# A change to a kernel

A Trainium2 kernel in raw Bass. Each change is traced through the code before it is run; then its result is given, and at the end why.

## The inputs

From the reference program:

~~~python
kernel_name = 'mk_perceiver_d1_seqx_r4_47c91e'
~~~

The reference program's inputs, by name, type and shape:

~~~text
x: float32 [64, 32, 512]
ctx_1024: float32 [64, 257, 256]
L0_xattn_Wq: float32 [512, 2048]
L0_xattn_Wk: float32 [256, 2048]
L0_xattn_Wv: float32 [256, 2048]
L0_xattn_Wo: float32 [2048, 512]
L0_xattn_gq: float32 [128]
L0_xattn_gk: float32 [128]
L0_attn_key: float32 [2, 512, 512]
L0_attn_value: float32 [2, 512, 512]
L0_attn_Wqkv: float32 [1536, 512]
L0_attn_Wproj: float32 [512, 512]
L0_attn_bproj: float32 [512]
L0_ffn_gate_w: float32 [8, 512]
L0_ffn_gate_b: float32 [8]
L0_ffn_bias: float32 [8]
L0_ffn_w1: float32 [8, 352, 512]
L0_ffn_b1: float32 [8, 352]
L0_ffn_w2: float32 [8, 512, 352]
L0_ffn_b2: float32 [8, 512]
~~~

## The kernel

This version passes the check below. Parts that the changes do not touch are left out, as marked.

~~~python
from contextlib import ExitStack
import concourse.bass as bass
from concourse import mybir
F32 = mybir.dt.float32
F32R = mybir.dt.float32r
ALU = mybir.AluOpType
ACT = mybir.ActivationFunctionType
AX_X = mybir.AxisListType.X
P = 128
BANK = 512
EPS = 1e-5
LOWEST = -3.0e38
# ... lines 13 to 26 left out
    def sbuf(self, name, shape, dtype=F32):
        return self.stack.enter_context(self.nc.sbuf_tensor(f"{self.phase}_{name}", shape, dtype))
# ... lines 29 to 33 left out
    def sem(self, name):
        self.sems.append(self.nc.alloc_semaphore(f"{self.phase}_{name}"))
        return self.sems[-1]
def shared_constants(nc, ident, minus_half, eps):
    with ExitStack() as stack:
        mem = Memory(nc, stack, "const")
# ... lines 40 to 49 left out
def queries(nc, x, wq, wk_t, gq, gk, scores_scratch, ident, minus_half, eps):
    B, Q, M = x.shape
    D, H, C = wk_t.shape
    MC, CC, HG = M // P, C // P, H // 4
    BT = P // Q
    T = 2
# ... lines 56 to 62 stand in the diff
        piece = [mem.sbuf(f"piece{i}", [P, H * D]) for i in range(2)]
        gain = mem.sbuf("gain", [P, 3])
        wq_hl = mem.pair("wq", [P, MC, H * D])
        wk_hl = mem.pair("wk", [P, H, C])
        x_in = mem.sbuf("x_in", [P, T, M])
# ... lines 68 to 71 left out
        x_hl = mem.pair("x", [P, MC, W])
        q_sb = mem.sbuf("q_sb", [P, 2, T, 4, D])
        q_sq = mem.sbuf("q_sq", [P, T, 4, D])
# ... lines 75 to 83 left out
        piece_in = [mem.sem(f"piece_in{i}") for i in range(2)]
        gains_in = mem.sem("gains_in")
        gain_made = mem.sem("gain_made")
        wk_scaled = mem.sem("wk_scaled")
        w_hi = mem.sem("w_hi")
        w_lo = mem.sem("w_lo")
        x_loaded = mem.sem("x_loaded")
# ... lines 91 to 94 left out
        x_normed = mem.sem("x_normed")
        xt_ready = mem.sem("xt_ready")
# ... lines 97 to 106 left out
        out_ready = mem.sem("out_ready")
# ... lines 108 to 122 stand in the diff
                block_of(i, False, False)
            block_of(BLOCKS - 1, False, True)
# ... lines 125 to 141 stand in the diff
                    for c in range(CC):
                        sp.dma_start(out_blocks[i, :, :, c, 4 * Q * n:4 * Q * (n + 1)],
# ... lines 144 to 152 stand in the diff
                            store(i - 1, n + HG - 2)
# ... lines 154 to 158 left out
            def norm_stats(dve, i):
                for t in range(T):
                    if t == 0:
                        dve.wait_ge(x_loaded, 16 * (i + 1))
                    dve.bn_stats(stats[:, t, :], x_in[:, t, :]).then_inc(x_stats, 1)
                dve.wait_ge(x_stats, T * (i + 1))
                dve.memset(spare[:, :], 0.0)
                for t in range(T):
                    dve.bn_aggr(moments[:, t, :], stats[:, t, :]).then_inc(x_moments, 1)
            def norm_apply(dve, i):
                for t in range(T):
                    dve.wait_ge(x_root, T * i + t + 1)
                    dve.tensor_scalar(x_norm[:, t, :], x_in[:, t, :], moments[:, t, 0:1], x_rstd[:, t, 1:2],
                                      ALU.subtract, ALU.mult).then_inc(x_normed, 1)
# ... lines 173 to 181 left out
            def _(pe):
                def x_transposes(i):
                    for t in range(T):
                        pe.wait_ge(x_normed, T * i + t + 1)
                        for c in range(MC):
                            done = pe.transpose(ps_xt[t][:, c * P:(c + 1) * P], x_norm[:, t, c * P:(c + 1) * P],
# ... lines 188 to 193 stand in the diff
                        if not (first and n == 0):
                            pe.wait_ge(q_copied, T * (HG * i + n) + t - 1)
                        for c in range(MC):
                            done = three_products(
                                pe, ps_q[t][:, :], [w[:, c, t * P:(t + 1) * P] for w in x_hl],
                                [w[:, c, n * BANK:(n + 1) * BANK] for w in wq_hl], c == 0, c == MC - 1)
                        done.then_inc(q_ready, 1)
                def q_transposes(i, n, first):
                    for t in range(T):
# ... lines 203 to 205 left out
                        for h in range(4):
                            done = pe.transpose(ps_qt[t][:, h * P:(h + 1) * P], q_sb[:, n % 2, t, h, :],
# ... lines 208 to 213 stand in the diff
                            pe.wait_ge(out_by_act if h % 2 == 0 else out_by_dve, 2 * (HG * i + n) + h // 2)
                        for c in range(CC):
                            done = three_products(
                                pe, ps_out[h % 2][:, c * W:(c + 1) * W],
                                [w[:, 4 * n + h, c * P:(c + 1) * P] for w in wk_hl],
# ... lines 219 to 225 stand in the diff
                        if n == HG - 1 and not last:
# ... lines 227 to 231 left out
                        if n >= 2:
# ... lines 233 to 250 stand in the diff
                        if t == 0 and not first:
                            act.wait_ge(q_ready, T * HG * i)
                        act.activation(x_hl[0][:, :, t * P:(t + 1) * P],
                                       ps_xt[t][:, :].rearrange("p (c w) -> p c w", c=MC),
                                       ACT.Copy).then_inc(xt_hi, 1)
                def q_copy(i, n, first):
                    for t in range(T):
# ... lines 258 to 260 left out
                        act.activation(q_sb[:, n % 2, t, :, :],
                                       ps_q[t][:, :].rearrange("p (h d) -> p h d", h=4),
                                       ACT.Copy).then_inc(q_copied, 1)
                def q_high(i, n, first):
                    for t in range(T):
                        act.wait_ge(qt_ready, T * (HG * i + n) + t + 1)
                        if not (first and n < 2):
                            act.wait_ge(out_ready, 4 * (HG * i + n - 2) + 4)
                        act.activation(q_hl[n % 2][0][:, :, t * P:(t + 1) * P],
                                       ps_qt[t][:, :].rearrange("p (h w) -> p h w", h=4),
                                       ACT.Copy).then_inc(qt_hi, 1)
                def read_out(i, n, first):
                    if not (first and n < 2):
                        act.wait_ge(stored[n % 2], 16 * CC * (HG // 2 * i + n // 2))
                    for h in (0, 2):
                        act.wait_ge(out_ready, 4 * (HG * i + n) + h + 1)
                        act.activation(
                            staged[n % 2][:, :, :, h * Q:(h + 1) * Q].rearrange("p b c q -> p c b q"),
                            ps_out[h % 2][:, :].rearrange("p (c b q) -> p c b q", c=CC, q=Q),
                            ACT.Copy).then_inc(out_by_act, 1)
# ... lines 281 to 286 stand in the diff
                        if n >= 1:
                            q_high(i, n - 1, first)
                        elif not first:
                            q_high(i - 1, HG - 1, False)
                        if n >= 2:
# ... lines 292 to 297 stand in the diff
                read_out(BLOCKS - 1, HG - 1, False)
            @block.vector
            def _(dve):
                norm_stats(dve, 0)
# ... lines 302 to 316 stand in the diff
                        dve.wait_ge(xt_hi, T * i + t + 1)
                        dve.tensor_tensor(x_hl[1][:, :, t * P:(t + 1) * P],
                                          ps_xt[t][:, :].rearrange("p (c w) -> p c w", c=MC),
                                          x_hl[0][:, :, t * P:(t + 1) * P].bitcast(F32),
                                          ALU.subtract).then_inc(xt_lo, 1)
                def q_squares(i, n, first):
                    for t in range(T):
# ... lines 324 to 328 left out
                        for h in range(4):
                            done = dve.tensor_tensor_reduce(
                                q_sq[:, t, h, :], q_sb[:, n % 2, t, h, :], q_sb[:, n % 2, t, h, :], 1.0 / D, EPS,
                                ALU.mult, ALU.add, q_var[:, n % 2, t, h:h + 1])
                        done.then_inc(q_summed, 1)
                def q_low(i, n):
                    for t in range(T):
                        dve.wait_ge(qt_hi, T * (HG * i + n) + t + 1)
                        dve.tensor_tensor(q_hl[n % 2][1][:, :, t * P:(t + 1) * P],
                                          ps_qt[t][:, :].rearrange("p (h w) -> p h w", h=4),
                                          q_hl[n % 2][0][:, :, t * P:(t + 1) * P].bitcast(F32),
                                          ALU.subtract).then_inc(qt_lo, 1)
# ... lines 341 to 348 left out
                        ).then_inc(out_by_dve, 1)
# ... lines 350 to 361 stand in the diff
                            q_low(i, n - 1)
                        elif not first:
                            q_low(i - 1, HG - 1)
                        if n >= 2:
# ... lines 366 to 371 stand in the diff
                read_out(BLOCKS - 1, HG - 1, False)
            @block.gpsimd
            def _(pool):
                norm_root(pool, 0)
                def q_norm(i, n):
                    for t in range(T):
                        at = T * (HG * i + n) + t + 1
                        pool.wait_ge(q_summed, at)
                        pool.tensor_tensor(q_rstd[:, n % 2, t, :], q_var[:, n % 2, t, :], minus_half[:, 0:4],
                                           ALU.pow).then_inc(q_root, 1)
                        pool.wait_ge(q_root, at)
                        pool.tensor_tensor(q_sb[:, n % 2, t, :, :], q_sb[:, n % 2, t, :, :],
                                           q_rstd[:, n % 2, t, :].unsqueeze(2).to_broadcast([P, 4, D]),
                                           ALU.mult).then_inc(q_scaled, 1)
# ... lines 386 to 392 stand in the diff
    B, _, CC, SP2 = ctx_t.shape
    ST = 2
    L = ST * P
    S = L + 1
    HD = wk.shape[1]
    C = CC * P
    H = HD // P
    HG = H // 4
    Q = P // 4
# ... lines 402 to 413 stand in the diff
        ctx_t_in = [mem.sbuf(f"ctx_t_in{i}", [P, CC, SP2]) for i in range(2)]
        ctx_t_hl = [mem.pair(f"ctx_t{i}", [P, CC, SP2]) for i in range(2)]
        rows_in = [mem.sbuf(f"rows_in{i}", [P, ST, C]) for i in range(2)]
        row_in = [mem.sbuf(f"row_in{i}", [LAST, C]) for i in range(2)]
        rows_hl = mem.pair("rows", [P, ST, C])
        row_parts = mem.sbuf("row_parts", [LAST, C], F32R)
        q_in = [mem.sbuf(f"q_in{i}", [P, CC, H * Q]) for i in range(2)]
        q_hl = mem.pair("q", [P, CC, H * Q])
        k_sq = [mem.sbuf(f"k_sq{i}", [P, BANK]) for i in range(2)]
# ... lines 423 to 444 left out
        spare2 = mem.sbuf("spare2", [P, 1])
# ... lines 446 to 452 stand in the diff
        last_loaded = mem.sem("last_loaded")
        last_hi = mem.sem("last_hi")
        last_lo = mem.sem("last_lo")
# ... lines 456 to 503 left out
        with nc.Block() as block:
            @block.sync
            def _(sp):
# ... lines 507 to 510 left out
                def load_rows(i, k):
# ... lines 512 to 517 left out
                    sp.dma_start(row_in[k % 2][0:LAST:Q, :],
                                 ctx_last[b].to_broadcast([3, C])).then_inc(rows_loaded[k % 2], 16)
# ... lines 520 to 525 left out
                def store(i, k):
# ... lines 527 to 539 stand in the diff
                def one(i, k):
# ... lines 541 to 549 left out
                store(B // 2 - 1, 1)
                for s in stored:
                    sp.wait_ge(s, 16 * B // 2)
            @block.tensor
            def _(pe):
# ... lines 555 to 578 left out
                def one(i, k):
# ... lines 580 to 616 left out
                    for c in range(CC):
                        for t in range(ST):
                            three_products(pe, ps_turn[c][:, :], [w[:, t, c * P:(c + 1) * P] for w in rows_hl],
# ... lines 620 to 628 stand in the diff
                pe.wait_ge(spread_made, 1)
# ... lines 630 to 637 left out
            def _(act):
                def square(g, place, first):
# ... lines 640 to 642 left out
                    act.activation(k_sq[place][:, :], ps_keys[place][:, :], ACT.Square,
                                   scale=float(P) ** -0.5).then_inc(keys_squared, 1)
# ... lines 645 to 652 left out
                def one(i, k):
# ... lines 654 to 675 left out
                    for t in range(ST):
                        act.wait_ge(probs_turned, 3 * (2 * i + k) + t + 1)
                        act.activation(probs_hl[0][:, t, :], ps_turn[t][:, :], ACT.Copy).then_inc(probs_hi, 1)
                    act.wait_ge(probs_turned, 3 * (2 * i + k) + 3)
                    act.activation(prob_parts[:, :], ps_scores[0][0:LAST, :], ACT.Copy).then_inc(probs_hi, 1)
                    squares(i, k + 1, range(5, UNITS))
                    if within(i, k - 2):
                        act.wait_ge(stored[k % 2], 16 * i)
# ... lines 684 to 692 stand in the diff
                turned_high(0, P)
                act.wait_ge(last_turned, 1)
                act.activation(last_factor[:, :, :], ps_turn[0][:, :].rearrange("p (g b) -> p g b", g=HG),
                               ACT.Copy).then_inc(last_kept, 1)
                by_pairs(act, one, 1)
            @block.vector
            def _(dve):
# ... lines 700 to 702 left out
                def sums(i, k, units):
                    if within(i, k):
                        for u in units:
                            if u % KN == 0:
                                dve.wait_ge(keys_var, ST * (2 * i + k - 1) + u // KN + 2)
                            dve.wait_ge(keys_squared, unit(i, k, u) + 1)
                            at = u % KN * 4
                            sum_heads(k_ms[:, u // KN, at:at + 4], u % 2)
# ... lines 711 to 732 left out
                def q_high(i, k):
                    dve.wait_ge(q_loaded[k % 2], 16 * (i + k // 2 + 1))
                    dve.tensor_copy(q_hl[0][:, :, :], q_in[k % 2][:, :, :]).then_inc(q_hi, 1)
                def ctx_t_high(i, k):
                    dve.wait_ge(ctx_t_loaded[k % 2], 16 * (i + k // 2 + 1))
                    dve.tensor_copy(ctx_t_hl[k % 2][0][:, :, :], ctx_t_in[k % 2][:, :, :]).then_inc(ctx_t_hi, 1)
# ... lines 739 to 742 left out
                def one(i, k):
# ... lines 744 to 749 left out
                    if within(i, k + 1):
                        q_high(i, k + 1)
                    if within(i, k + 2):
                        ctx_t_high(i, k + 2)
# ... lines 754 to 764 left out
                    for t in range(ST):
                        dve.wait_ge(probs_hi, 3 * b + t + 1)
                        dve.tensor_tensor(probs_hl[1][:, t, :], ps_turn[t][:, :],
                                          probs_hl[0][:, t, :].bitcast(F32), ALU.subtract).then_inc(probs_lo, 1)
                    dve.wait_ge(probs_hi, 3 * b + 3)
# ... lines 770 to 788 stand in the diff
                for u in range(UNITS):
                    dve.wait_ge(keys_squared, unit(0, 0, u) + 1)
                    sum_heads(k_ms[:, u // KN, u % KN * 4:u % KN * 4 + 4], u % 2)
# ... lines 792 to 794 left out
            def _(pool):
                def q_low(i, k):
                    pool.wait_ge(q_hi, 2 * i + k + 1)
                    pool.tensor_tensor(q_hl[1][:, :, :], q_in[k % 2][:, :, :], q_hl[0][:, :, :].bitcast(F32),
                                       ALU.subtract).then_inc(q_lo, 1)
                def ctx_t_low(i, k):
                    pool.wait_ge(ctx_t_hi, 2 * i + k + 1)
                    pool.tensor_tensor(ctx_t_hl[k % 2][1][:, :, :], ctx_t_in[k % 2][:, :, :],
                                       ctx_t_hl[k % 2][0][:, :, :].bitcast(F32), ALU.subtract).then_inc(ctx_t_lo, 1)
                def rows_low(i, k):
                    pool.wait_ge(rows_hi, 2 * (2 * i + k) + 2)
                    pool.tensor_tensor(rows_hl[1][:, :, :], rows_in[k % 2][:, :, :], rows_hl[0][:, :, :].bitcast(F32),
                                       ALU.subtract).then_inc(rows_lo, 1)
# ... lines 808 to 829 left out
                pool.memset(last_in[:, :, :], 0.0).then_inc(padded, 1)
                for r in row_in:
                    pool.memset(r[:, :], 0.0).then_inc(padded, 1)
                pool.memset(zeros[:, :], 0.0).then_inc(padded, 1)
                pool.memset(spread_f32[:, :, :], 0.0).then_inc(spread_filled, 1)
                for part in range(2):
                    pool.wait_ge(spread_filled, part + 1)
                    view = spread_f32[:, :, :].rearrange("p g (h q) -> p (g h) q", h=4)
# ... lines 838 to 846 stand in the diff
                pool.tensor_tensor(last_var[:, :], last_ms[:, :], eps[:, 0:1].to_broadcast([P, H]),
# ... lines 848 to 855 left out
def project_values(nc, x, wv, wo, values_scratch, x_res):
    B, Q, M = x.shape
    _, _, CC, H, _ = values_scratch.shape
    D = wv.shape[1] // H
    HG = H // 4
    BT = P // Q
    T = 2
    W = T * P
    BLOCKS = B // (T * BT)
# ... lines 865 to 871 stand in the diff
        piece = [mem.sbuf(f"piece{i}", [P, 4 * BANK]) for i in range(2)]
        wv_hl = mem.pair("wv", [P, CC, H * D])
        wo_hl = mem.pair("wo", [P, H, M])
# ... lines 875 to 877 left out
        x_in = mem.sbuf("x_in", [P, T, M])
        ps_o = mem.banks("ps_o", 4)
        ps_y = mem.banks("ps_y", T)
        piece_in = [mem.sem(f"piece_in{i}") for i in range(2)]
        w_hi = mem.sem("w_hi")
        w_lo = mem.sem("w_lo")
        u_loaded = [mem.sem(f"u_loaded{i}") for i in range(2)]
        x_loaded = mem.sem("x_loaded")
# ... lines 886 to 888 left out
        o_hi = mem.sem("o_hi")
# ... lines 890 to 898 stand in the diff
                block_of(i)
            for i in range(BLOCKS - peel_last, BLOCKS):
                block_of(i)
        def after(i, n, steps):
            return not isinstance(i, int) or HG * i + n >= steps
        with nc.Block() as block:
            @block.sync
            def _(sp):
                def load(i, n):
                    if after(i, n, 2):
                        sp.wait_ge(u_lo, HG * i + n - 1)
                    for c in range(CC):
                        sp.dma_start(u_in[n % 2][:, :, c, :],
                                     in_blocks[i + n // HG, :, :, c, 4 * Q * (n % HG):4 * Q * (n % HG + 1)]
                                     ).then_inc(u_loaded[n % 2], 16)
# ... lines 914 to 929 stand in the diff
                        sp.wait_ge(y_added, T * i)
                    sp.dma_start(x_in[:, :, :], x_blocks[i]).then_inc(x_loaded, 16)
                    for n in range(HG):
                        if not (isinstance(i, int) and i == LAST and n >= HG - 2):
                            load(i, n + 2)
                each_block(sp, block_of)
# ... lines 936 to 941 stand in the diff
                        if h % 2 == 0 and after(i, n, 2):
                            pe.wait_ge(o_lo, 2 * (HG * i + n - 2) + h // 2 + 1)
                        for c in range(CC):
                            done = three_products(
                                pe, bank[:, h % 2 * W:(h % 2 + 1) * W],
                                [w[:, c, (4 * n + h) * D:(4 * n + h + 1) * D] for w in wv_hl],
                                [w[:, :, c, h * Q:(h + 1) * Q] for w in u_hl], c == 0, c == CC - 1)
                        if h % 2:
                            done.then_inc(o_ready, 1)
# ... lines 951 to 957 stand in the diff
                        for h in range(4):
                            done = three_products(
                                pe, ps_y[t][:, :], [w[:, h, t * P:(t + 1) * P] for w in o_hl[n % 2]],
# ... lines 961 to 967 stand in the diff
                        if n >= 1:
# ... lines 969 to 981 stand in the diff
                        act.wait_ge(o_ready, 2 * (HG * i + n))
                    act.activation(u_hl[0][:, :, :, :], u_in[n % 2][:, :, :, :], ACT.Copy).then_inc(u_hi, 1)
                def o_high(i, n):
                    for j in range(2):
                        act.wait_ge(o_ready, 2 * (HG * i + n) + j + 1)
# ... lines 987 to 1008 stand in the diff
                    dve.tensor_tensor(u_hl[1][:, :, :, :], u_in[n % 2][:, :, :, :],
                                      u_hl[0][:, :, :, :].bitcast(F32), ALU.subtract).then_inc(u_lo, 1)
                def o_low(i, n):
                    for j in range(2):
                        dve.wait_ge(o_hi, 2 * (HG * i + n) + j + 1)
                        dve.tensor_tensor(o_hl[n % 2][1][:, 2 * j:2 * j + 2, :],
                                          ps_o[n % 2 * 2 + j][:, :].rearrange("p (h w) -> p h w", h=2),
                                          o_hl[n % 2][0][:, 2 * j:2 * j + 2, :].bitcast(F32),
                                          ALU.subtract).then_inc(o_lo, 1)
                def add(i):
                    dve.wait_ge(x_loaded, 16 * (i + 1))
                    for t in range(T):
                        dve.wait_ge(y_ready, T * i + t + 1)
# ... lines 1022 to 1039 stand in the diff
    M, _ = wqkv_t.shape
    MC = M // P
    D, BT = 32, 4
    Q = P // BT
    H = M // D
    HG = H // 4
    T = 4
# ... lines 1047 to 1049 left out
    with ExitStack() as stack:
        mem = Memory(nc, stack, "s")
        piece = [mem.sbuf(f"piece{i}", [P, 3 * M]) for i in range(2)]
        w_hl = mem.pair("w", [P, MC, 3 * M])
# ... lines 1054 to 1073 left out
        piece_in = [mem.sem(f"piece_in{i}") for i in range(2)]
        w_hi = mem.sem("w_hi")
        w_lo = mem.sem("w_lo")
# ... lines 1077 to 1081 left out
        x_normed = mem.sem("x_normed")
        xt_ready = mem.sem("xt_ready")
# ... lines 1084 to 1110 left out
        with nc.Block() as block:
# ... lines 1112 to 1173 left out
            def _(act):
# ... lines 1175 to 1177 left out
                def block_of(i):
# ... lines 1179 to 1183 left out
                    for u in range(0, UNITS, 2):
                        act.wait_ge(qkv_ready, UNITS * i + u + 1)
                        dst = qk_t[:, u, :] if u < 2 * HG else v_sb[:, u - 2 * HG, :]
# ... lines 1187 to 1224 left out
            def _(dve):
# ... lines 1226 to 1232 left out
                def block_of(i):
# ... lines 1234 to 1250 left out
                    for u in range(1, UNITS, 2):
                        dve.wait_ge(qkv_ready, UNITS * i + u + 1)
                        dst = qk_t[:, u, :] if u < 2 * HG else v_sb[:, u - 2 * HG, :]
                        dve.tensor_copy(dst, ps_b[:, u % 4, :]).then_inc(qkv_by_dve, 1)
                    for t in range(T):
                        at = T * i + t + 1
# ... lines 1257 to 1299 left out
def project_and_route(nc, wproj_t, bproj, gate_t, gate_b, bias, x_res, mixed, x_hl, logits, ident, minus_half, eps):
    M = wproj_t.shape[0]
    MC = M // P
# ... lines 1303 to 1305 left out
    with ExitStack() as stack:
        mem = Memory(nc, stack, "p")
        piece = mem.sbuf("piece", [P, MC, M])
# ... lines 1309 to 1324 left out
        w_hi = mem.sem("w_hi")
        w_lo = mem.sem("w_lo")
# ... lines 1327 to 1335 left out
        x_normed = mem.sem("x_normed")
        xt_ready = mem.sem("xt_ready")
# ... lines 1338 to 1509 left out
def gate(nc, logits, gates):
    _, T, E = logits.shape
    with ExitStack() as stack:
        mem = Memory(nc, stack, "g")
# ... lines 1514 to 1530 left out
        with nc.Block() as block:
# ... lines 1532 to 1540 left out
            def _(dve):
                dve.wait_ge(ranked, E)
                scores = logits
                for i in range(2):
                    at = 6 * i
# ... lines 1546 to 1583 left out
def experts(nc, w1_t, b1_t, w2_t, b2, x_res, x_hl, gates, room, out):
    E, M, F = w1_t.shape
    MC = M // P
# ... lines 1587 to 1589 left out
    T = 4
# ... lines 1591 to 1597 left out
        mem = Memory(nc, stack, "e")
# ... lines 1599 to 1614 left out
        w_hi = mem.sem("w_hi")
        w_lo = mem.sem("w_lo")
# ... lines 1617 to 1640 left out
                def load(i, k):
                    if within(i, k - 1):
                        sp.wait_ge(w_lo, 2 * (2 * i + k))
                    e = 2 * i + k
                    sp.dma_start(w1_in[:, :, :], w1_t[e].rearrange("(c p) f -> p c f", p=P)).then_inc(loaded, 16)
                    sp.dma_start(w2_in[:, 0:FC - 1, :],
                                 w2_t[e, 0:(FC - 1) * P].rearrange("(c p) m -> p c m", p=P)).then_inc(loaded, 16)
                    sp.dma_start(w2_in[0:REST, FC - 1, :], w2_t[e, (FC - 1) * P:F]).then_inc(loaded, 16)
                    sp.dma_start(w2_in[REST:REST + 1, FC - 1, :], b2[e]).then_inc(loaded, 16)
# ... lines 1650 to 1780 left out
def perceiver_layer(nc, a, out):
    B, Q, M = a["x"].shape
    C = a["wk"].shape[0]
    H = a["wk_t"].shape[1]
# ... lines 1785 to 1789 left out
        mem = Memory(nc, stack, "all")
# ... lines 1791 to 1809 left out
def kernel(**inputs):
# ... lines 1811 to 1814 left out
    B, Q, M = g["x"].shape
    _, S, C = g["ctx_1024"].shape
    D = g["xattn_gq"].shape[0]
    H = g["xattn_Wk"].shape[1] // D
    E, F, _ = g["ffn_w1"].shape
# ... lines 1820 to 1844 left out
~~~

## The check

Each version is built for the chip and then run in the instruction-level simulator with its race detector on. The run must end, and the outputs must be finite and agree with the reference within bounds. A version can fail by a data race, a semaphore race, a deadlock, NaN or inf, wrong values, a read of memory that it has not written, or a refusal by the build. The simulator fills memory that was never written with NaN and refuses most reads of bytes that still belong to an earlier tile. The race detector takes semaphore waits and drains, with what follows from them, as order. Queue order serves between TensorE's matmuls and transposes, except in the row-tile case below; on another engine it does not order a compute instruction's write after an earlier compute instruction's read, whatever the distance. It also counts as data races, when nothing orders them, two engines on one PSUM bank and 32-partition quadrant, reads included; two matmuls from different row tiles of one tiling mode into one bank and quadrant; and two Pool instructions in which different Q7 cores both read or both write the same 16 partitions, the cores being counted from each operand's start partition. A wait on an engine's compute instruction covers its earlier compute instructions. Most reads of SBUF or PSUM bytes last written under another tensor's name are refused, padding included.

## Change 1, to the kernel above

~~~diff
--- before.py
+++ after.py
@@ -56,7 +56,7 @@
     W = T * P
     BLOCKS = B // (T * BT)
     x_blocks = x.rearrange("(i t b) q m -> i (b q) t m", t=T, b=BT)
-    wq_rows = wq.rearrange("(c p) n -> c p n", p=P)
+    wq_rows = wq.rearrange("(c p) n -> p c n", p=P)
     out_blocks = scores_scratch.rearrange("(i b) p c h q -> i p b c (h q)", b=T * BT)
     with ExitStack() as stack:
         mem = Memory(nc, stack, "q")
@@ -108,15 +108,26 @@
         out_by_act = mem.sem("out_by_act")
         out_by_dve = mem.sem("out_by_dve")
         stored = [mem.sem(f"stored{i}") for i in range(2)]
-        WQ_PIECES, WK_PIECES = MC, H * C // (H * D)
-        PIECES = WQ_PIECES + WK_PIECES
         wk_flat = wk_t.rearrange("d h c -> d (h c)")
         wk_hl_flat = [w[:, :, :].rearrange("p h c -> p (h c)") for w in wk_hl]
+        PW = H * D
+        WK_PIECES = H * C // PW
+        pieces = [("wq", n) for n in range(HG - 1)] + [("wk", 0), ("wq", HG - 1)]
+        pieces += [("wk", n) for n in range(1, WK_PIECES)]
+        PIECES = len(pieces)
+        SPLIT_BEFORE = {0: (0, 1), 1: (2,), 2: (3,), 3: (4,)}
+        SPLIT_AFTER = range(5, PIECES)
+        def scaled_before(k):
+            return sum(kind == "wk" for kind, _ in pieces[:k + 1])
         def half_of_piece(k, which):
-            if k < WQ_PIECES:
-                return wq_hl[which][:, k, :]
-            at = (k - WQ_PIECES) * H * D
-            return wk_hl_flat[which][:, at:at + H * D]
+            kind, n = pieces[k]
+            if kind == "wq":
+                return wq_hl[which][:, :, n * BANK:(n + 1) * BANK]
+            return wk_hl_flat[which][:, n * PW:(n + 1) * PW]
+        def raw_piece(k):
+            if pieces[k][0] == "wq":
+                return piece[k % 2][:, :].rearrange("p (c n) -> p c n", c=MC)
+            return piece[k % 2][:, :]
         def each_block(eng, block_of):
             block_of(0, True, False)
             with eng.Fori(1, BLOCKS - 1) as i:
@@ -125,17 +136,20 @@
         with nc.Block() as block:
             @block.sync
             def _(sp):
+                def load_x(i):
+                    sp.wait_ge(x_normed, T * i)
+                    sp.dma_start(x_in[:, :, :], x_blocks[i]).then_inc(x_loaded, 16)
                 sp.dma_start(x_in[:, :, :], x_blocks[0]).then_inc(x_loaded, 16)
                 sp.dma_start(gain[:, 0:1], gq.rearrange("(d a) -> d a", a=1)).then_inc(gains_in, 16)
                 sp.dma_start(gain[:, 1:2], gk.rearrange("(d a) -> d a", a=1)).then_inc(gains_in, 16)
                 for k in range(PIECES):
                     if k >= 2:
                         sp.wait_ge(w_lo, k - 1)
-                    if k < WQ_PIECES:
-                        src = wq_rows[k]
-                    else:
-                        src = wk_flat[:, (k - WQ_PIECES) * H * D:(k - WQ_PIECES + 1) * H * D]
-                    sp.dma_start(piece[k % 2][:, :], src).then_inc(piece_in[k % 2], 16)
+                    kind, n = pieces[k]
+                    src = wq_rows[:, :, n * BANK:(n + 1) * BANK] if kind == "wq" else wk_flat[:, n * PW:(n + 1) * PW]
+                    sp.dma_start(raw_piece(k), src).then_inc(piece_in[k % 2], 16)
+                    if k == 1:
+                        load_x(1)
                 def store(i, n):
                     sp.wait_ge(out_by_act, 2 * (HG * i + n) + 2)
                     sp.wait_ge(out_by_dve, 2 * (HG * i + n) + 2)
@@ -144,9 +158,8 @@
                                      staged[n % 2][:, :, c, :]).then_inc(stored[n % 2], 16)
                 def block_of(i, first, last):
                     for n in range(HG):
-                        if n == 0 and not last:
-                            sp.wait_ge(x_normed, T * (i + 1))
-                            sp.dma_start(x_in[:, :, :], x_blocks[i + 1]).then_inc(x_loaded, 16)
+                        if n == 0 and not first and not last:
+                            load_x(i + 1)
                         if n >= 2:
                             store(i, n - 2)
                         elif not first:
@@ -188,6 +201,8 @@
                                                 ident[:, :])
                         done.then_inc(xt_ready, 1)
                 def project(i, n, first):
+                    if first:
+                        pe.wait_ge(w_lo, pieces.index(("wq", n)) + 1)
                     for t in range(T):
                         if n == 0:
                             pe.wait_ge(xt_lo, T * (i + 1))
@@ -208,6 +223,8 @@
                                                 ident[:, :])
                         done.then_inc(qt_ready, 1)
                 def through_wk(i, n, first):
+                    if first and n == 0:
+                        pe.wait_ge(w_lo, pieces.index(("wk", 0)) + 1)
                     pe.wait_ge(qt_lo, T * (HG * i + n) + T)
                     for h in range(4):
                         if not (first and n == 0 and h < 2):
@@ -219,7 +236,6 @@
                                 [w[:, h, :] for w in q_hl[n % 2]], True, True)
                         done.then_inc(out_ready, 1)
                 x_transposes(0)
-                pe.wait_ge(w_lo, PIECES)
                 def block_of(i, first, last):
                     for n in range(HG):
                         project(i, n, first)
@@ -233,18 +249,20 @@
                             through_wk(i, n - 2, first)
                         elif not first:
                             through_wk(i - 1, n + HG - 2, False)
+                    if first:
+                        pe.wait_ge(w_lo, PIECES)
                 each_block(pe, block_of)
                 q_transposes(BLOCKS - 1, HG - 1, False)
                 through_wk(BLOCKS - 1, HG - 2, False)
                 through_wk(BLOCKS - 1, HG - 1, False)
             @block.scalar
             def _(act):
-                for k in range(PIECES):
-                    if k < WQ_PIECES:
+                def split_high(k):
+                    if pieces[k][0] == "wq":
                         act.wait_ge(piece_in[k % 2], 16 * (k // 2 + 1))
                     else:
-                        act.wait_ge(wk_scaled, k - WQ_PIECES + 1)
-                    act.activation(half_of_piece(k, 0), piece[k % 2][:, :], ACT.Copy).then_inc(w_hi, 1)
+                        act.wait_ge(wk_scaled, scaled_before(k))
+                    act.activation(half_of_piece(k, 0), raw_piece(k), ACT.Copy).then_inc(w_hi, 1)
                 def x_high(i, first):
                     for t in range(T):
                         act.wait_ge(xt_ready, T * i + t + 1)
@@ -281,6 +299,9 @@
                 x_high(0, True)
                 def block_of(i, first, last):
                     for n in range(HG):
+                        if first:
+                            for k in SPLIT_BEFORE[n]:
+                                split_high(k)
                         q_copy(i, n, first)
                         if n == HG - 1 and not last:
                             x_high(i + 1, False)
@@ -292,6 +313,9 @@
                             read_out(i, n - 2, first)
                         elif not first:
                             read_out(i - 1, n + HG - 2, False)
+                    if first:
+                        for k in SPLIT_AFTER:
+                            split_high(k)
                 each_block(act, block_of)
                 q_high(BLOCKS - 1, HG - 1, False)
                 read_out(BLOCKS - 1, HG - 2, False)
@@ -302,15 +326,14 @@
                 norm_apply(dve, 0)
                 dve.wait_ge(gains_in, 32)
                 dve.tensor_tensor(gain[:, 2:3], gain[:, 0:1], gain[:, 1:2], ALU.mult).then_inc(gain_made, 1)
-                for k in range(PIECES):
-                    if k == WQ_PIECES:
+                def split_low(k):
+                    if pieces[k][0] == "wk":
                         dve.wait_ge(gain_made, 1)
-                    if k >= WQ_PIECES:
                         dve.wait_ge(piece_in[k % 2], 16 * (k // 2 + 1))
-                        dve.tensor_scalar(piece[k % 2][:, :], piece[k % 2][:, :], gain[:, 2:3], float(D) ** -0.5,
+                        dve.tensor_scalar(raw_piece(k), raw_piece(k), gain[:, 2:3], float(D) ** -0.5,
                                           ALU.mult, ALU.mult).then_inc(wk_scaled, 1)
                     dve.wait_ge(w_hi, k + 1)
-                    dve.tensor_tensor(half_of_piece(k, 1), piece[k % 2][:, :], half_of_piece(k, 0).bitcast(F32),
+                    dve.tensor_tensor(half_of_piece(k, 1), raw_piece(k), half_of_piece(k, 0).bitcast(F32),
                                       ALU.subtract).then_inc(w_lo, 1)
                 def x_low(i):
                     for t in range(T):
@@ -350,12 +373,10 @@
                 x_low(0)
                 def block_of(i, first, last):
                     for n in range(HG):
+                        if first:
+                            for k in SPLIT_BEFORE[n]:
+                                split_low(k)
                         q_squares(i, n, first)
-                        if n == 1 and not last:
-                            norm_stats(dve, i + 1)
-                        if n == 2 and not last:
-                            dve.wait_ge(xt_ready, T * (i + 1))
-                            norm_apply(dve, i + 1)
                         if n == HG - 1 and not last:
                             x_low(i + 1)
                         if n >= 1:
@@ -366,6 +387,14 @@
                             read_out(i, n - 2, first)
                         elif not first:
                             read_out(i - 1, n + HG - 2, False)
+                        if n == 0 and not last:
+                            norm_stats(dve, i + 1)
+                        if n == 1 and not last:
+                            dve.wait_ge(xt_ready, T * (i + 1))
+                            norm_apply(dve, i + 1)
+                    if first:
+                        for k in SPLIT_AFTER:
+                            split_low(k)
                 each_block(dve, block_of)
                 q_low(BLOCKS - 1, HG - 1)
                 read_out(BLOCKS - 1, HG - 2, False)
@@ -386,7 +415,7 @@
                 def block_of(i, first, last):
                     for n in range(HG):
                         q_norm(i, n)
-                        if n == 1 and not last:
+                        if n == 0 and not last:
                             norm_root(pool, i + 1)
                 each_block(pool, block_of)
 def attend(nc, ctx_t, ctx_rows, ctx_last, last_t, wk, scores_scratch, values_scratch, ident, minus_half, eps):
@@ -402,12 +431,12 @@
     KN = HD // BANK
     UNITS = ST * KN
     LAST = 2 * Q + 1
-    wk_rows = wk.rearrange("(c p) n -> c p n", p=P)
+    wk_rows = wk.rearrange("(c p) (j n) -> j p c n", p=P, n=BANK)
     def within(i, k):
         return not isinstance(i, int) or 0 <= 2 * i + k < B
     with ExitStack() as stack:
         mem = Memory(nc, stack, "a")
-        piece = [mem.sbuf(f"piece{i}", [P, HD]) for i in range(CC)]
+        piece = [mem.sbuf(f"piece{i}", [P, CC, BANK]) for i in range(KN)]
         wk_hl = mem.pair("wk", [P, CC, HD])
         last_in = mem.sbuf("last_in", [P, CC, P])
         last_hl = mem.pair("last", [P, CC, P])
@@ -446,7 +475,7 @@
         ps_scores = mem.banks("ps_scores", HG)
         ps_keys = mem.banks("ps_keys", 2)
         ps_turn = mem.banks("ps_turn", 2)
-        piece_in = [mem.sem(f"piece_in{i}") for i in range(CC)]
+        piece_in = [mem.sem(f"piece_in{i}") for i in range(KN)]
         wk_hi = mem.sem("wk_hi")
         wk_lo = mem.sem("wk_lo")
         padded = mem.sem("padded")
@@ -527,13 +556,15 @@
                     sp.wait_ge(out_copied, CC * (2 * i + k + 1))
                     sp.dma_start(values_scratch[2 * i + k].rearrange("p c h q -> p c (h q)"),
                                  out_sb[k % 2][:, :, :]).then_inc(stored[k % 2], 16)
-                for c in range(CC):
-                    sp.dma_start(piece[c][:, :], wk_rows[c]).then_inc(piece_in[c], 16)
+                sp.dma_start(piece[0][:, :, :], wk_rows[0]).then_inc(piece_in[0], 16)
+                sp.wait_ge(padded, 1)
+                sp.dma_start(last_in[:, :, 0:B], last_t.rearrange("(c p) b -> p c b", p=P)).then_inc(last_loaded, 16)
+                for n in range(1, KN):
+                    sp.dma_start(piece[n][:, :, :], wk_rows[n]).then_inc(piece_in[n], 16)
                 load_ctx_t(0, 0)
                 load_ctx_t(0, 1)
                 load_q(0, 0)
                 sp.wait_ge(padded, 3)
-                sp.dma_start(last_in[:, :, 0:B], last_t.rearrange("(c p) b -> p c b", p=P)).then_inc(last_loaded, 16)
                 load_rows(0, 0)
                 load_q(0, 1)
                 load_ctx_t(0, 2)
@@ -620,9 +651,9 @@
                                            [w[:, t, :] for w in probs_hl], t == 0, False)
                         pe.matmul(ps_turn[c][:, :], row_parts[:, c * P:(c + 1) * P], prob_parts[:, :],
                                   start=False, stop=True).then_inc(out_ready, 1)
-                pe.wait_ge(wk_lo, CC)
                 pe.wait_ge(last_lo, 1)
                 for n in range(KN):
+                    pe.wait_ge(wk_lo, n + 1)
                     last_keys(n)
                 keys(0, 0, range(UNITS))
                 turn_factors(0, [last_rstd[:, :]])
@@ -684,9 +715,10 @@
                     for c in range(CC):
                         act.wait_ge(out_ready, CC * (2 * i + k) + c + 1)
                         act.activation(out_sb[k % 2][:, c, :], ps_turn[c][:, :], ACT.Copy).then_inc(out_copied, 1)
-                for c in range(CC):
-                    act.wait_ge(piece_in[c], 16)
-                    act.activation(wk_hl[0][:, c, :], piece[c][:, :], ACT.Copy).then_inc(wk_hi, 1)
+                for n in range(KN):
+                    act.wait_ge(piece_in[n], 16)
+                    act.activation(wk_hl[0][:, :, n * BANK:(n + 1) * BANK], piece[n][:, :, :],
+                                   ACT.Copy).then_inc(wk_hi, 1)
                 for n in range(KN):
                     square(n, n % 2, n < 2)
                 squares(0, 0, range(UNITS))
@@ -770,19 +802,23 @@
                     dve.tensor_tensor(prob_parts[2 * Q:LAST, :], ps_scores[0][2 * Q:LAST, :],
                                       prob_parts[2 * Q:LAST, :].bitcast(F32), ALU.subtract).then_inc(probs_lo, 1)
                     sums(i, k + 1, range(5, UNITS))
+                dve.wait_ge(last_loaded, 16)
+                dve.tensor_copy(last_hl[0][:, :, :], last_in[:, :, :]).then_inc(last_hi, 1)
+                dve.wait_ge(last_hi, 1)
+                dve.tensor_tensor(last_hl[1][:, :, :], last_in[:, :, :], last_hl[0][:, :, :].bitcast(F32),
+                                  ALU.subtract).then_inc(last_lo, 1)
+                for n in range(KN):
+                    dve.wait_ge(wk_hi, n + 1)
+                    dve.tensor_tensor(wk_hl[1][:, :, n * BANK:(n + 1) * BANK], piece[n][:, :, :],
+                                      wk_hl[0][:, :, n * BANK:(n + 1) * BANK].bitcast(F32),
+                                      ALU.subtract).then_inc(wk_lo, 1)
+                ctx_t_high(0, 0)
+                ctx_t_high(0, 1)
+                q_high(0, 0)
                 dve.wait_ge(padded, 4)
                 dve.tensor_copy(turned_parts[:, :], zeros[:, :])
                 dve.wait_ge(spread_filled, 3)
                 dve.tensor_copy(spread[:, :, :], spread_f32[:, :, :]).then_inc(spread_made, 1)
-                ctx_t_high(0, 0)
-                ctx_t_high(0, 1)
-                q_high(0, 0)
-                dve.wait_ge(last_loaded, 16)
-                dve.tensor_copy(last_hl[0][:, :, :], last_in[:, :, :]).then_inc(last_hi, 1)
-                for c in range(CC):
-                    dve.wait_ge(wk_hi, c + 1)
-                    dve.tensor_tensor(wk_hl[1][:, c, :], piece[c][:, :], wk_hl[0][:, c, :].bitcast(F32),
-                                      ALU.subtract).then_inc(wk_lo, 1)
                 for n in range(KN):
                     dve.wait_ge(keys_squared, n + 1)
                     sum_heads(last_ms[:, 4 * n:4 * n + 4], n % 2)
@@ -838,9 +874,6 @@
                     pool.affine_select(out=view, in_=view, compare_op=ALU.not_equal, fill=1.0, base=part * Q,
                                        pattern=[[1, H], [0, Q]], channel_multiplier=-1).then_inc(spread_filled, 1)
                 ctx_t_low(0, 0)
-                pool.wait_ge(last_hi, 1)
-                pool.tensor_tensor(last_hl[1][:, :, :], last_in[:, :, :], last_hl[0][:, :, :].bitcast(F32),
-                                   ALU.subtract).then_inc(last_lo, 1)
                 ctx_t_low(0, 1)
                 q_low(0, 0)
                 pool.wait_ge(keys_summed, KN)
@@ -865,7 +898,7 @@
     LAST = BLOCKS - 1
     x_blocks = x.rearrange("(i t b) q m -> i (b q) t m", t=T, b=BT)
     in_blocks = values_scratch.rearrange("(i b) p c h q -> i p b c (h q)", b=T * BT)
-    wv_rows = wv.rearrange("(c p) n -> c p n", p=P)
+    wv_groups = wv.rearrange("(c p) (g n) -> g p c n", p=P, n=BANK)
     wo_groups = wo.rearrange("(g h d) m -> g d h m", h=4, d=D)
     with ExitStack() as stack:
         mem = Memory(nc, stack, "v")
@@ -890,9 +923,18 @@
         o_lo = mem.sem("o_lo")
         y_ready = mem.sem("y_ready")
         y_added = mem.sem("y_added")
-        PIECES = CC + HG
-        halves = [[w[:, c, :] for w in wv_hl] for c in range(CC)] + [
-            [w[:, 4 * g:4 * g + 4, :].rearrange("p h m -> p (h m)") for w in wo_hl] for g in range(HG)]
+        pieces = [("wv", 0), ("wv", 1)] + [(kind, g + 2 * (kind == "wv")) for g in range(HG)
+                                           for kind in ("wo", "wv") if g + 2 * (kind == "wv") < HG]
+        PIECES = len(pieces)
+        SPLIT_BEFORE = {0: (0,), 1: (1, 2, 3), 2: (4, 5), 3: (6,)}
+        SPLIT_AFTER = (7,)
+        def raw_piece(k):
+            if pieces[k][0] == "wv":
+                return piece[k % 2][:, 0:CC * BANK].rearrange("p (c n) -> p c n", c=CC)
+            return piece[k % 2][:, :].rearrange("p (h m) -> p h m", h=4)
+        def half_of_piece(k, which):
+            kind, g = pieces[k]
+            return wv_hl[which][:, :, g * BANK:(g + 1) * BANK] if kind == "wv" else wo_hl[which][:, 4 * g:4 * g + 4, :]
         def each_block(eng, block_of, peel_last=1):
             block_of(0)
             with eng.Fori(1, BLOCKS - peel_last) as i:
@@ -914,16 +956,14 @@
                 def load_piece(k):
                     if k >= 2:
                         sp.wait_ge(w_lo, k - 1)
-                    if k < CC:
-                        dst, src = piece[k % 2][:, :], wv_rows[k]
-                    else:
-                        dst, src = piece[k % 2][:, :].rearrange("p (h m) -> p h m", h=4), wo_groups[k - CC]
-                    sp.dma_start(dst, src).then_inc(piece_in[k % 2], 16)
-                for k in range(CC):
+                    kind, g = pieces[k]
+                    sp.dma_start(raw_piece(k), (wv_groups if kind == "wv" else wo_groups)[g]
+                                 ).then_inc(piece_in[k % 2], 16)
+                load(0, 0)
+                for k in range(2):
                     load_piece(k)
-                load(0, 0)
                 load(0, 1)
-                for k in range(CC, PIECES):
+                for k in range(2, PIECES):
                     load_piece(k)
                 def block_of(i):
                     if after(i, 0, 1):
@@ -936,6 +976,8 @@
             @block.tensor
             def _(pe):
                 def through_wv(i, n):
+                    if isinstance(i, int) and i == 0:
+                        pe.wait_ge(w_lo, pieces.index(("wv", n)) + 1)
                     pe.wait_ge(u_lo, HG * i + n + 1)
                     for h in range(4):
                         bank = ps_o[n % 2 * 2 + h // 2]
@@ -951,7 +993,7 @@
                 def through_wo(i, n):
                     pe.wait_ge(o_lo, 2 * (HG * i + n) + 2)
                     if isinstance(i, int) and i == 0:
-                        pe.wait_ge(w_lo, CC + n + 1)
+                        pe.wait_ge(w_lo, pieces.index(("wo", n)) + 1)
                     for t in range(T):
                         if n == 0 and after(i, n, 1):
                             pe.wait_ge(y_added, T * (i - 1) + t + 1)
@@ -961,7 +1003,6 @@
                                 [w[:, 4 * n + h, :] for w in wo_hl], n == 0 and h == 0, n == HG - 1 and h == 3)
                         if n == HG - 1:
                             done.then_inc(y_ready, 1)
-                pe.wait_ge(w_lo, CC)
                 def block_of(i):
                     for n in range(HG):
                         through_wv(i, n)
@@ -969,13 +1010,15 @@
                             through_wo(i, n - 1)
                         elif after(i, n, 1):
                             through_wo(i - 1, HG - 1)
+                    if isinstance(i, int) and i == 0:
+                        pe.wait_ge(w_lo, PIECES)
                 each_block(pe, block_of)
                 through_wo(LAST, HG - 1)
             @block.scalar
             def _(act):
                 def piece_high(k):
                     act.wait_ge(piece_in[k % 2], 16 * (k // 2 + 1))
-                    act.activation(halves[k][0], piece[k % 2][:, :], ACT.Copy).then_inc(w_hi, 1)
+                    act.activation(half_of_piece(k, 0), raw_piece(k), ACT.Copy).then_inc(w_hi, 1)
                 def u_high(i, n):
                     act.wait_ge(u_loaded[n % 2], 16 * CC * (HG // 2 * i + n // 2 + 1))
                     if after(i, n, 1):
@@ -987,22 +1030,25 @@
                         act.activation(o_hl[n % 2][0][:, 2 * j:2 * j + 2, :],
                                        ps_o[n % 2 * 2 + j][:, :].rearrange("p (h w) -> p h w", h=2),
                                        ACT.Copy).then_inc(o_hi, 1)
-                for k in range(CC):
-                    piece_high(k)
                 u_high(0, 0)
-                for k in range(CC, PIECES):
-                    piece_high(k)
                 def block_of(i):
+                    first = isinstance(i, int) and i == 0
                     for n in range(HG):
+                        if first:
+                            for k in SPLIT_BEFORE[n]:
+                                piece_high(k)
                         o_high(i, n)
                         if not (isinstance(i, int) and i == LAST and n == HG - 1):
                             u_high(i, n + 1)
+                    if first:
+                        for k in SPLIT_AFTER:
+                            piece_high(k)
                 each_block(act, block_of)
             @block.vector
             def _(dve):
                 def piece_low(k):
                     dve.wait_ge(w_hi, k + 1)
-                    dve.tensor_tensor(halves[k][1], piece[k % 2][:, :], halves[k][0].bitcast(F32),
+                    dve.tensor_tensor(half_of_piece(k, 1), raw_piece(k), half_of_piece(k, 0).bitcast(F32),
                                       ALU.subtract).then_inc(w_lo, 1)
                 def u_low(i, n):
                     dve.wait_ge(u_hi, HG * i + n + 1)
@@ -1022,18 +1068,21 @@
                         dve.tensor_tensor(x_res[:, bass.ds(T * i + t, 1), :],
                                           ps_y[t][:, :].unsqueeze(1), x_in[:, t:t + 1, :],
                                           ALU.add).then_inc(y_added, 1)
-                for k in range(CC):
-                    piece_low(k)
                 u_low(0, 0)
-                for k in range(CC, PIECES):
-                    piece_low(k)
                 def block_of(i):
+                    first = isinstance(i, int) and i == 0
                     for n in range(HG):
+                        if first:
+                            for k in SPLIT_BEFORE[n]:
+                                piece_low(k)
                         o_low(i, n)
                         if not (isinstance(i, int) and i == LAST and n == HG - 1):
                             u_low(i, n + 1)
                         if n == 0 and after(i, n, 1):
                             add(i - 1)
+                    if first:
+                        for k in SPLIT_AFTER:
+                            piece_low(k)
                 each_block(dve, block_of)
                 add(LAST)
 def self_attend(nc, wqkv_t, x_res, mixed, ident, minus_half, eps):
~~~

### Trace

1. Hunks in order.
 - queries: `wq_rows` becomes "p c n". The list `pieces` and `raw_piece` are new and the body of `half_of_piece` changes, on `piece[0..1]`, `wq_hl`, `wk_hl`.
 - queries SP: `load_x(1)` follows piece 1; block 0 no longer loads x.
 - queries PE: `w_lo` waits go per piece. ACT and DVE: splits move into block 0. `norm_stats`, `norm_apply` and `norm_root` come one n earlier.
 - attend: `piece` becomes KN tiles [P, CC, BANK] with KN semaphores. `last_in` loads after `padded` 1. The low half of `last` moves from Pool to DVE. PE waits `wk_lo` per n.
 - project_values: pieces of wv and wo interleave through two slots; splits move into block 0 on ACT and DVE; SP loads and PE waits are reordered.

2. Sizes. `SPLIT_BEFORE` is indexed by n for every n in `range(HG)` and has keys 0 to 3. In project_values `SPLIT_AFTER = (7,)` needs eight pieces, which is 2·HG, so HG = 4 and H = 16. `piece` of [P, 4 * BANK] viewed as h=4 gives M = 512, MC = 4. `ps_out` holds CC·W = CC·256 in one 512 bank, so CC = 2. With D = 128, PW = 2048 and WK_PIECES = 16·256/2048 = 2. The queries pieces are wq0, wq1, wq2, wk0, wq3, wk1. A wq piece is 4·512 = 2048 elements, exactly one slot.

3. Queries, slot reuse: can piece k overwrite k−2 too early? SP waits `w_lo` k−1, reached when `split_low(k-2)` finishes. That low half waited `w_hi` k−1, so ACT's read is over too. For wk, DVE scales in place after `piece_in`, ACT waits `scaled_before(3)` = 1 and `scaled_before(5)` = 2, and DVE waits `w_hi` before subtracting. Ordered on both slots.

4. Queries, PE coverage: does any product read an unsplit weight? `project(0, n)` waits `w_lo` 1, 2, 3, 5. `through_wk(0,0)` waits 4, and wk0 holds heads 0 to 7, which serve n = 0 and 1. Heads 8 to 15 are read from block 1 on, after `pe.wait_ge(w_lo, PIECES)`. All reads are covered.

5. Queries, can the splits lock up? SP issues piece 5 after `w_lo` 4, which DVE gives at its n = 2 split. Stores come after that, but `read_out` in block 0 touches only n = 0 and 1, where `if not (first and n < 2)` skips the `stored` wait. Piece 4 needs `w_lo` 3, given at n = 1 on PE-independent splits. `x_in` for block 1 needs only `x_normed` 2, given before any split. No circle here.

6. Queries, moved norms. In block i `norm_stats(i+1)` waits `x_loaded` 16·(i+2); its DMA came after SP saw `x_normed` T·(i+1). Thus the reads of `x_in`, `moments` and `x_rstd` by `norm_apply(i)` precede the new writes. `norm_root(i+1)` on Pool follows `q_norm(i,0)`, whose `q_summed` comes from DVE's `q_squares(i,0)`, ahead of `norm_stats`. `norm_apply(i+1)` at n = 1 waits `xt_ready` T·(i+1), so the transposes of block i are done with `x_norm`. The last trip, i = BLOCKS−2 in the loop, loads BLOCKS−1; the last block loads nothing. Counts agree.

7. Attend, `last_in`: is `padded` 1 the right memset? The first `padded` increment shown is `pool.memset(last_in[:, :, :], 0.0)`, and the row memsets give 2 and 3 later on the same engine. `load_rows(0, 0)` still follows `padded` 3. DVE's low half waits `last_hi` before reading its own high half, as the Trainium skill's VectorE page requires for a read after write on that engine. `last_lo` still reaches 1 for PE.

8. Attend, weights: piece n is split into columns n·512 to (n+1)·512 of both halves, and PE waits `wk_lo` n+1 before `last_keys(n)`. The body of `last_keys` is left out. `piece` stays 16 KiB per partition: 4·2·512·4 bytes against 2·2048·4. DVE's later `padded` 4 and `spread_filled` 3 come from Pool lines ahead of `ctx_t_low(0, 0)`, so moving DVE's `ctx_t_high` ahead makes no cycle.

9. project_values, piece order: wv0, wv1, wo0, wv2, wo1, wv3, wo2, wo3. ACT and DVE split 0 at n = 0; 1, 2, 3 at n = 1; 4, 5 at n = 2; 6 at n = 3; 7 after. PE's waits for wv are 1, 2, 4, 6 and for wo 3, 5, 7, 8, which match this order.

10. project_values, SP by hand: `load(0, 0)`, pieces 0 and 1, `load(0, 1)`, then `for k in range(2, PIECES)`. The waits for k = 2..7 are `w_lo` 1, 2, 3, 4, 5, 6. Only after piece 7 does `block_of(0)` run, whose `load(i, n + 2)` at n = 0 is the issue of `load(0, 2)`. Question: does anything before `w_lo` 6 need `load(0, 2)`?

11. ACT by hand: `u_high(0,0)` waits `u_loaded[0]` 16·2·1 = 32, met. At n = 0: `piece_high(0)`, `o_high(0,0)`, `u_high(0,1)` on `u_loaded[1]` 32, met by `load(0, 1)`. At n = 1: `piece_high(1)`, `(2)`, `(3)`, then `o_high(0,1)`, then `u_high(0, 2)`. That last waits `u_loaded[0]` for 16·2·(0 + 1 + 1) = 64. Only `load(0, 0)` has been issued on that semaphore, so it stands at 32.

12. At that point `w_hi` is 4 (pieces 0 to 3), so DVE can bring `w_lo` to 4 at most. SP has issued piece 5 (wait 4) and stands at piece 6 on `sp.wait_ge(w_lo, 5)`. `w_lo` 5 needs `piece_high(4)`, which ACT runs at n = 2, behind `u_high(0, 2)`. `u_high(0, 2)` needs `load(0, 2)`, which SP issues behind pieces 6 and 7. The circle is closed: SP waits for ACT and ACT waits for SP.

13. Is there another source? `u_loaded` is incremented only in `load`, in the printed lines, and `after(0, 2, 2)` adds a wait rather than an early issue. The former version split all pieces before its blocks, so SP never held `load(0, 2)` behind an in-block split. DVE stops too, at `u_low(0, 2)` on `u_hi` 3; PE stops at `through_wv(0, 2)` for `u_lo` 3.

14. Weighing: queries and attend trace clean in the printed lines. The circle in project_values depends on no timing and happens on every schedule in its first block. The forecast is that the run stops there, with SP on `w_lo` 5 and ACT on `u_loaded[0]` 64.

Verdict before the run: it deadlocks (chance of passing: 3 in 100).

### Result

The version deadlocked.

~~~text
DeadlockException: Deadlock detected!
simulate(): machine quiescent with 16 timeline(s) still parked — deadlock:
  core 0 I-4296: parked on SemWait { wait: SyncWait { sync_type: semaphore, id: 103, ant_name: Some("v_w_lo"), wait_mode: sem_ge_imm, wait_value: Some(5), wait_reg: None }, receive_overhead_ns: 0 }
  core 0 I-4475: parked on SemWait { wait: SyncWait { sync_type: semaphore, id: 108, ant_name: Some("v_u_lo"), wait_mode: sem_ge_imm, wait_value: Some(3), wait_reg: None }, receive_overhead_ns: 12 }
  core 0 I-5116: parked on SemWait { wait: SyncWait { sync_type: semaphore, id: 104, ant_name: Some("v_u_loaded0"), wait_mode: sem_ge_imm, wait_value: Some(64), wait_reg: None }, receive_overhead_ns: 4 }
  core 0 I-5273: parked on SemWait { wait: SyncWait { sync_type: semaphore, id: 107, ant_name: Some("v_u_hi"), wait_mode: sem_ge_imm, wait_value: Some(3), wait_reg: None }, receive_overhead_ns: 7 }
[cut]
~~~

## Trying a fix

Steps 10 to 12 found this circle. I-4296 is SP, parked on `v_w_lo` 5 before piece 6; I-5116 is ACT, on `v_u_loaded0` 64; `v_u_lo` 3 and `v_u_hi` 3 follow. The repair must issue `load(0, 2)` before piece 6.

~~~diff
--- before.py
+++ after.py
@@ -964,5 +964,5 @@
                     load_piece(k)
                 load(0, 1)
-                for k in range(2, PIECES):
+                for k in range(2, 4):
                     load_piece(k)
                 def block_of(i):
@@ -973,4 +973,7 @@
                         if not (isinstance(i, int) and i == LAST and n >= HG - 2):
                             load(i, n + 2)
+                        if isinstance(i, int) and i == 0:
+                            for k in range(2 * n + 4, min(2 * n + 6, PIECES)):
+                                load_piece(k)
                 each_block(sp, block_of)
             @block.tensor
~~~

SP now issues `load(0, 2)`, pieces 4 and 5, `load(0, 3)`, pieces 6 and 7, then the next block's two loads. Piece 6 waits for `w_lo` 5, given at n = 2, after `u_high(0, 2)` has its data; piece 7 waits for 6, given there too, before `u_high(0, 4)` needs its load. Every piece is still issued once, and no memory is added. The main risk is a race or a wrong value that the deadlock hid. Chance of passing: 88 in 100.

The patched version passed the check.

The run confirms that the circle in project_values is gone and that it hid no further fault that the check finds; the patched version was not run on a chip. The patch cures the fault by changing SP's issue order alone, with no wait added or removed. The interleaved pieces and in-block splits all stay, and `SPLIT_BEFORE` needed no change. In block 0, `load(0, 3)` and its wait for `u_lo` 2 now stand ahead of pieces 6 and 7. The word "must" above is too strong: by the printed lines, splitting pieces 4 and 5 at n = 1 on ACT and DVE, ahead of `u_high(0, 2)`, would also open the circle, since SP could then pass its waits for `w_lo` 5 and 6; that version was not run.

## Why change 1 failed

The deciding rule is that each engine issues its own stream in order, so a wait at the head of SP's stream also holds back the loads behind it. The earlier kernel split every piece before its blocks, needing only `load(0, 0)`, already issued. A chip would hang too; the Trainium skill's page on debugging hangs names unsatisfiable semaphore waits as a cause.

The trace in hindsight. Steps 10 to 12 decided it: SP's order, ACT's unmet wait and the closed circle. Step 13 names the two followers rightly. Step 5 is wrong to call the queries splits independent of PE: ACT runs `x_high(0, True)`, which waits for PE's `xt_ready`, before its first split, and the n = 1 split also stands behind the n = 0 work on PE's products. Its finding of no circle stands, because `x_transposes(0)` needs no weight and `project(0, 0)` needs only `w_lo` 1, given at n = 0. Recounted: eight pieces, SP waits 1 to 6, PE waits 1, 2, 4, 6 and 3, 5, 7, 8; these hold.

The patched version keeps the queries and attend changes, so the check raises nothing against steps 3 to 8. Step 8 touched `last_keys`, whose body is left out, and said so.

To carry over. When weight splits move from a prologue into the first block, walk the loader's queue against the consumer's order. Check that no piece load that waits on an in-block split stands ahead of a data load which the splitting engine needs, directly or through another engine, before reaching the split.
